# A change to a kernel

A Trainium2 kernel in raw Bass. Each change is traced through the code before it is run; then its result is given, and at the end why.

## The inputs

From the reference program:

~~~python
kernel_name = 'mk_gnn_preln_d4_gnn_r8_d9ea29'
~~~

The reference program's inputs, by name, type and shape:

~~~text
x: float32 [12500, 64]
src: int32 [200000]
dst: int32 [200000]
edge_attr_8: float32 [200000, 8]
L0_gnn_pp_W1: float32 [64, 64]
L0_gnn_pp_b1: float32 [64]
L0_gnn_pp_W2: float32 [64, 64]
L0_gnn_pp_b2: float32 [64]
L0_gnn_pi_W1: float32 [128, 64]
L0_gnn_pi_b1: float32 [64]
L0_gnn_pi_W2: float32 [64, 64]
L0_gnn_pi_b2: float32 [64]
L0_gnn_pi_W3: float32 [64, 512]
L0_gnn_ii_W1: float32 [64, 64]
L0_gnn_ii_b1: float32 [64]
L0_gnn_ii_W2: float32 [64, 64]
L0_gnn_ii_b2: float32 [64]
L1_gnn_W1: float32 [64, 64]
L1_gnn_W2: float32 [64, 64]
L1_gnn_W3: float32 [64, 64]
L3_gnn_eps: float32 []
L3_gnn_W1: float32 [64, 64]
L3_gnn_b1: float32 [64]
L3_gnn_W2: float32 [64, 64]
L3_gnn_b2: float32 [64]
~~~

## The kernel

This version passes the check below. Parts that the changes do not touch are left out, as marked.

~~~python
import itertools
import numpy as np
import concourse.bass as bass
from concourse import mybir
from contextlib import ExitStack
F32 = mybir.dt.float32
F16 = mybir.dt.float16
F8 = mybir.dt.float8e4
I32 = mybir.dt.int32
U8 = mybir.dt.uint8
ALU = mybir.AluOpType
ACT = mybir.ActivationFunctionType
AX = mybir.AxisListType
P = 128
# ... lines 15 to 22 left out
GT = TILES // GROUPS
GC = GT * P
BANKS = 4
BC = GC // BANKS
LO = 2048.0
# ... lines 28 to 34 stand in the diff
RUN = KP * UC
A_BYTES = BLOCKS_OF_UNITS * P * len(PARTS) * BU * RUN
SLOTS = 3
XT = 7
BD = 5
UB = -(-UC // BD)
BLOCKS = UD * UB
BQ = -(-BLOCKS // P)
PIECES = -(-BQ // 4)
FAR = 1 << 14
W = 64
ET = 8
HT = ET // 2
EG = ET * P
# ... lines 49 to 51 left out
ETILES = EGROUPS * ET
CT = HT + 1
# ... lines 54 to 58 left out
ROWS = -(-N_EDGES // P) + 1
COUNT_GROUPS = EGROUPS - 2
COUNTED = UD * UB
blocks_before = lambda g: COUNTED * min(max(g, 0), COUNT_GROUPS) // COUNT_GROUPS
# ... lines 63 to 73 stand in the diff
        self.eng, self.sem, self.start, self.n = eng, sem, start, 0
    def mark(self, ins):
        ins.then_inc(self.sem, 1)
        self.n += 1
# ... lines 78 to 98 left out
def build(nc, w, out):
# ... lines 100 to 105 left out
    messages = nc.dram_tensor("messages", (EP, D + 1), F32, kind="Internal").ap()
    rows16 = nc.dram_tensor("feature_rows", (NP, D), F32, kind="Internal").ap()
    irregular = nc.dram_tensor("irregular", (1, 1), I32, kind="Internal").ap()
    G = {"messages": messages, "rows": rows16, "irregular": irregular, "src": w["srcT"], "dst": w["dstT"], "dst_local": dst_local, "basis16": basis16}
    G["tables"] = [nc.dram_tensor(f"table_rows{i}", (NP, 2 * D), F16, kind="Internal").ap() for i in range(2)]
    A_units = A.rearrange("(b p s u x) -> b p s u x", p=P, s=len(PARTS), u=BU, x=RUN)
    with ExitStack() as ctx:
        sb = lambda n, s, d: ctx.enter_context(nc.sbuf_tensor(n, s, d))
        T = {}
# ... lines 115 to 118 left out
        T["iota_w"] = sb("iota_w", [P, P], F32)
# ... lines 120 to 146 left out
def prepare(nc, T, x, w, Us, Ud, dst_local, basis16, irregular):
    with ExitStack() as c:
        sb = lambda n, s, d: c.enter_context(nc.sbuf_tensor(n, s, d))
        ps = lambda n, s: c.enter_context(nc.psum_tensor(n, s, F32))
# ... lines 151 to 169 left out
        row_of, at = sb("row_of", [P, BQ], I32), sb("at", [P, BQ], I32)
# ... lines 171 to 200 left out
        ends = rec[:, :, :].rearrange("p q (e h) -> p q e h", h=2)
        base = samples[:, :].rearrange("p (g t) -> p g t", t=HT)[:, :, 0]
        S = {n: sem("p_" + n) for n in (
# ... lines 204 to 209 stand in the diff
        records = pairs.rearrange("(r n) -> r n", n=2)
        tiles_of = lambda i: slice(GT * (i // 4) + 4 * (i % 4), GT * (i // 4) + 4 * (i % 4) + COLS[i % 4] // P)
        inside = lambda i: 0 <= i < CHUNKS
        blk = c.enter_context(nc.Block())
        @blk.sync
        def _(sp):
            sp.dma_start(dT[:, :], w["dstT"]).then_inc(S["dT"], 16)
            by_tile = x[0:(TILES - 1) * P, :].rearrange("(k p) d -> p k d", p=P)
            for g in range(GROUPS):
                last = min((g + 1) * GT, TILES - 1)
                sp.dma_start(x_sb[:, g * GT:last, :], by_tile[:, g * GT:last, :]).then_inc(x_in[g], 16)
            sp.wait_ge(S["xinit"], 1)
            sp.dma_start(x_sb[0:TAIL, TILES - 1, :], x[(TILES - 1) * P:N_NODES, :]).then_inc(x_in[GROUPS - 1], 16)
            sp.dma_start(targets, w["dst_seq"][EG:2 * EG + EP + EG].rearrange("(p h e) -> p h e", h=4, e=EH)).then_inc(S["targets"], 16)
            sp.wait_ge(S["zrow"], 1)
            sp.dma_start(Ud[NP:NP + W, :], T["id_lo"][0:W, :].bitcast(F16).unsqueeze(1).to_broadcast([W, 2, P])).then_inc(S["st"], 16)
# ... lines 226 to 233 left out
            def store(i):
                sp.wait_ge(S["low"], i + 1)
                n = COLS[i % 4] // P
                for s, to in enumerate((Us, Ud[0:NP, :])):
                    sp.dma_start(to.rearrange("(k p) d -> p k d", p=P)[:, tiles_of(i), :], uv[i % 3][:, 0:n, s, :, :, :].rearrange("p k s h d -> p k (s h d)")).then_inc(S[f"st{i % 3}"], 16)
# ... lines 239 to 263 left out
        def _(pool):
            nc.gpsimd.iota(iota_i[:, 0:P], pattern=[[1, P]], base=0, channel_multiplier=0).then_inc(S["iotas"], 1)
            nc.gpsimd.iota(iota_i[:, P:P + 1], pattern=[[0, 1]], base=0, channel_multiplier=1).then_inc(S["iotas"], 1)
            nc.gpsimd.iota(iota_i[:, P + 1:P + 1 + BQ], pattern=[[P, BQ]], base=0, channel_multiplier=1).then_inc(S["iotas"], 1)
            nc.gpsimd.iota(pick_i[:, :, :, :], pattern=[[2, 4], [1, 2], [0, D]], base=0, channel_multiplier=0).then_inc(S["iotas"], 1)
            nc.gpsimd.iota(iota_c[:, :], pattern=[[1, TILES * BD]], base=0, channel_multiplier=0).then_inc(S["iotas"], 1)
            nc.gpsimd.memset(x_sb[:, TILES - 1, :], 0.0).then_inc(S["xinit"], 1)
            nc.gpsimd.memset(ident[:, :], 0.0).then_inc(S["id0"], 1)
            pool.wait_ge(S["id0"], 1)
            pool.affine_select(out=ident[:, :], in_=ident[:, :], compare_op=ALU.not_equal, fill=1.0,
                               base=0, pattern=[[-1, P]], channel_multiplier=1).then_inc(S["ident"], 1)
            for i in range(BP):
                pool.wait_ge(S["bas_hi"], i + 1)
                nc.gpsimd.tensor_tensor(bas[i % 2], bas[i % 2], bas16[i % 2][:, 0, :], ALU.subtract).then_inc(S["bas_rest"], 1)
            pool.wait_ge(S["chunk_at"], 1)
            pool.wait_ge(S["local"], 1)
            for q in range(BQ):
                pool.indirect_dma_start(rec[:, q, :], None, rows, bass.IndirectOffsetOnAxis(ap=row_of[:, q:q + 1], axis=0)).then_inc(S["chunk"], 16)
            pool.wait_ge(S["rec_at"], 1)
            for q in range(BQ):
                pool.indirect_dma_start(rec[:, q, :], None, records, bass.IndirectOffsetOnAxis(ap=at[:, q:q + 1], axis=0)).then_inc(S["rec"], 16)
        @blk.scalar
        def _(act):
# ... lines 287 to 332 left out
            def take_tables(i):
# ... lines 334 to 342 left out
                nc.scalar.copy(uv[i % 3][:, 0:n, 1, 0, :, :], v[:, :, 1, :].unsqueeze(2).to_broadcast(twice)).then_inc(S["tb_hi"], 1)
# ... lines 344 to 360 left out
            for i in range(2 * PIECES):
                act.wait_ge(S["turned"], i + 1)
                to = T["cell"] if i < PIECES else T["lane"]
                j = i % PIECES
                n = min(4, BQ - 4 * j) * P
                nc.scalar.copy(to[:, 512 * j:512 * j + n], (psA, psB)[i // 4 % 2][:, i % 4, 0:n]).then_inc(S["turned_ev"], 1)
        @blk.vector
        def _(dve):
# ... lines 369 to 386 left out
            nc.vector.tensor_copy(T["iota_w"][:, :], iota_i[:, 0:P])
# ... lines 388 to 406 left out
            def centre(g):
                dve.wait_ge(x_in[g], 32 if g == GROUPS - 1 else 16)
# ... lines 409 to 414 left out
            def scale(g):
# ... lines 416 to 419 left out
                nc.vector.scalar_tensor_tensor(out=hst[g % 2][:, :, :], in0=xc[:, :, :], scalar=0.0,
                                               in1=rstd.unsqueeze(2).to_broadcast(wide), op0=ALU.max, op1=ALU.mult).then_inc(S["h_ready"], 1)
                dve.wait_ge(S["h_ready"], g + 1)
            def lower(i):
# ... lines 424 to 434 left out
                nc.vector.tensor_scalar(uv[i % 3][:, 0:n, 1, 1, :, :], rest[i % 2][:, 0:n, 1, :].unsqueeze(2).to_broadcast(twice), LO, None, ALU.mult).then_inc(S["low"], 1)
# ... lines 436 to 459 left out
            nc.vector.tensor_tensor(local, targets, targets[:, :, 0].unsqueeze(2).to_broadcast([DP, 4, EH]), ALU.subtract).then_inc(S["local"], 1)
            for i in range(CHUNKS + 4):
# ... lines 462 to 464 left out
                if i % 4 == 3 and i // 4 + 2 < GROUPS:
                    find(2 * i + 1)
                    scale(i // 4 + 2)
                else:
                    find(2 * i + 1)
                find(2 * i + 2)
                if 2 * i + 1 == BQ:
                    ch(nc.vector.tensor_scalar(found[:, :], found[:, :], -1.0, 0.0, ALU.add, ALU.max))
                    nc.vector.tensor_scalar(row_of[:, :], found[:, :], float(ROWS - 1), None, ALU.min).then_inc(S["chunk_at"], 1)
                    nc.vector.tensor_copy(T["bases"][:, 2:2 + 2 * EGROUPS], base[0:1, :])
                if i == 9:
                    by_half = dT[:, :].rearrange("p (g t) -> p g t", t=HT)
                    nc.vector.memset(pairs_seen[:, :], 0.0)
                    nc.vector.memset(T["dloc"][:, 0, 0:1], -1.0)
                    nc.vector.tensor_tensor(T["dloc"][:, 1:, 0], by_half[:, 0:2 * EGROUPS - 1, HT - 1], base[:, 1:], ALU.subtract)
                    ch(nc.vector.tensor_tensor(T["dloc"][:, :, 1:], by_half, base.unsqueeze(2).to_broadcast([P, ETILES // HT, HT]), ALU.subtract))
                if i == 10:
                    ch(nc.vector.tensor_reduce(out=faults[:, 3:4], in_=T["dloc"][:, :, :].rearrange("p g t -> p (g t)"), op=ALU.max, axis=AX.X))
                    ch(nc.vector.tensor_scalar(faults[:, 3:4], faults[:, 3:4], W - 0.5, None, ALU.is_gt))
                    ch(nc.vector.scalar_tensor_tensor(out=faults[:, 3:4], in0=samples[:, HALF_0 * HT:HALF_0 * HT + 1], scalar=GATHER_FROM - 0.5, in1=faults[:, 3:4], op0=ALU.is_gt, op1=ALU.add))
                if i == 12:
                    dve.wait_ge(S["chunk"], 16 * BQ)
# ... lines 487 to 489 left out
                    nc.vector.scalar_tensor_tensor(out=at[:, :], in0=row_of[:, :], scalar=float(P), in1=found[:, :], op0=ALU.mult, op1=ALU.add).then_inc(S["rec_at"], 1)
# ... lines 491 to 503 left out
                if i == 16 + REACH:
                    ch(nc.vector.tensor_reduce(out=faults[:, 2:3], in_=pairs_seen[:, 0:near_by], op=ALU.add, axis=AX.X))
                    ch(nc.vector.tensor_scalar(faults[:, 2:3], faults[:, 2:3], 8.5, None, ALU.is_gt))
                    dve.wait_ge(S["rec"], 16 * BQ)
# ... lines 508 to 526 left out
        def _(pe):
            mm = nc.tensor.matmul
# ... lines 529 to 550 left out
                pe.sem_inc(S["passed"], 1)
# ... lines 552 to 554 left out
            def first_layer(i):
# ... lines 556 to 561 left out
                pe.sem_inc(S["passed"], 1)
                mm(psA[0:D, 2 + i % 2, 0:n], ppW1[:, :], hT[i % 2][:, 0:n], start=True, stop=True).then_inc(S["z1"], 1)
            def second_layer(i):
# ... lines 565 to 570 left out
                pe.sem_inc(S["passed"], 1)
                mm(psB[0:D, i % 2, 0:n], ppW2[:, :], t1T[i % 2][:, 0:n], start=True, stop=True).then_inc(S["z2"], 1)
# ... lines 573 to 578 left out
                pe.sem_inc(S["passed"], 1)
# ... lines 580 to 600 left out
            mm(psB[0:1, 3, 0:1], faults[:, 5:6], faults[:, 6:7], start=True, stop=True).then_inc(S["faultsum"], 1)
def edges(nc, T, A_units, Us, Ud, w, G):
    dst_seq, basis16 = w["dst_seq"], G["basis16"]
    with ExitStack() as c:
        sb = lambda n, s, d: c.enter_context(nc.sbuf_tensor(n, s, d))
        ps = lambda n, s: c.enter_context(nc.psum_tensor(n, s, F32))
# ... lines 607 to 625 left out
        ps_w = ps("ps_w", [P, 2, W])
        ps_c = two(ps, "ps_c", [P, 512])
        aggT = T["aggT"]
        S = {n: sem("e_" + n) for n in ("init rows_clear dst_in0 dst_in1 window_in0 window_in1 basis_in0 basis_in1 rows00 rows01 rows10 rows11 placed_from placed_to joined u_out copied z_done m_done tanh turned "
                                        "msg_out summed staged written lanes cells counted emptied kept0 kept1 passed").split()}
# ... lines 631 to 639 left out
        V = {n: sem("v_" + n) for n in "dve basis ends rows u u_out copied z m tanh turned msg stored back placed hot used taken".split()}
        blk = c.enter_context(nc.Block())
        def choose(eng, regular, general):
            flag = eng.value_load(G["irregular"], min_val=0, max_val=1)
# ... lines 644 to 647 left out
        def load_basis(eng, g, to, signal):
            eng.dma_start(to[0:2 * NB, :], basis16[:, bass.ds(g * EG, EG)]).then_inc(signal, 16)
# ... lines 650 to 655 left out
        def _(sp):
            sp.wait_ge(S["rows_clear"], 1)
            def regular(sp):
                def load_targets(g):
# ... lines 660 to 663 left out
                    sp.dma_start(dst_all[g % 2][:, :], G["dst_local"][g * EG:(g + 1) * EG].unsqueeze(0).to_broadcast([P, EG])).then_inc(S[f"dst_in{g % 2}"], 16)
                def load_window(g):
# ... lines 666 to 670 left out
                        sp.sem_inc(S["passed"], 1)
                    for h in range(2):
                        sp.dma_start(window[g % 2][:, h, :], Ud.rearrange("n (s d) -> (n s) d", s=2)[bass.ds(bases[h] * 2, 2 * W), :]).then_inc(S[f"window_in{g % 2}"], 16)
# ... lines 674 to 678 left out
                    sp.sem_inc(S["passed"], 1)
                    load_basis(sp, g, basis[g % 2], S[f"basis_in{g % 2}"])
                def write(g):
# ... lines 682 to 685 left out
                    for h in range(2):
                        if g or h:
                            sp.wait_ge(S["written"], 16 * (2 * g + h))
                        sp.sem_inc(S["passed"], 1)
                        sp.dma_start(aggT[:, bass.ds(bases[h], W)], stage[g % 2][:, h, :]).then_inc(S["written"], 16)
                def keep(g):
                    for unit_of in range(UD):
                        if UB * unit_of + UB - 1 in range(blocks_before(g), blocks_before(g + 1)):
                            sp.wait_ge(S["emptied"], UB * unit_of + UB)
                            sp.sem_inc(S["passed"], 1)
                            to = A_units[unit_of // BU, :, :, unit_of % BU, :]
                            sp.dma_start(to, unit[unit_of % 2][:, :, :].rearrange("p (s k) c -> p s (k c)", k=KP).bitcast(U8)).then_inc(S[f"kept{unit_of % 2}"], 16)
# ... lines 698 to 704 left out
                for q in range(2):
# ... lines 706 to 708 left out
                    sp.wait_ge(S[f"kept{q}"], 16 * (UD // 2))
                sp.wait_ge(S["written"], 32 * EGROUPS)
            def general(sp):
                with sp.Fori(0, EGROUPS) as g:
                    sp.wait_ge(V["z"], 8 * g)
                    sp.sem_inc(S["passed"], 1)
                    load_basis(sp, g, basis[0], V["basis"])
                    sp.wait_ge(V["msg"], g + 1)
                    sp.sem_inc(S["passed"], 1)
                    at = messages[bass.ds(g * EG, EG), :].rearrange("(t p) d -> p t d", p=P)
                    sp.dma_start(at, msg[0][:, :, :]).then_inc(V["stored"], 16)
                sp.wait_ge(V["stored"], 16 * EGROUPS)
                with sp.Fori(0, GROUPS) as group:
                    with sp.Fori(0, EGROUPS) as g:
                        n = group * EGROUPS + g
                        sp.wait_ge(V["used"], ET * n)
                        sp.sem_inc(S["passed"], 1)
                        at = messages[bass.ds(g * EG, EG), :].rearrange("(t p) d -> p t d", p=P)
                        sp.dma_start(msg[0][:, :, :], at).then_inc(V["back"], 16)
# ... lines 728 to 730 left out
        def _(pool):
            def regular(pool):
                for g in range(EGROUPS):
                    for i in range(ET):
                        h = i // HT
                        if i % HT == 0 and g >= 2:
                            pool.wait_ge(S["joined"], 2 * (g - 2) + h + 1)
                        at = g * ET + i
                        pool.indirect_dma_start(gathered[g % 2][:, i, :, :].rearrange("p s d -> p (s d)"), None, Us, bass.IndirectOffsetOnAxis(ap=T["plan"][:, at:at + 1], axis=0)).then_inc(S[f"rows{g % 2}{h}"], 16)
                for q in range(2):
                    for h in range(2):
                        pool.wait_ge(S[f"rows{q}{h}"], 16 * HT * (EGROUPS // 2))
            def general(pool):
                with pool.Fori(0, EGROUPS) as g:
                    pool.wait_ge(V["u"], 2 * g)
                    pool.sem_inc(S["passed"], 1)
                    pool.dma_start(ends[:, 0, :], G["src"][:, bass.ds(g * ET, ET)]).then_inc(V["ends"], 16)
                    pool.dma_start(ends[:, 1, :], G["dst"][:, bass.ds(g * ET, ET)]).then_inc(V["ends"], 16)
                    pool.wait_ge(V["ends"], 32 * g + 32)
                    pool.sem_inc(S["passed"], 1)
                    for end, nodes in enumerate((Us, Ud)):
                        for i in range(ET):
                            pool.indirect_dma_start(gathered[end][:, i, :, :].rearrange("p s d -> p (s d)"), None, nodes, bass.IndirectOffsetOnAxis(ap=ends[:, end, i:i + 1], axis=0)).then_inc(V["rows"], 16)
                pool.wait_ge(V["rows"], 32 * ET * EGROUPS)
            choose(pool, regular, general)
        @blk.scalar
        def _(act):
# ... lines 758 to 779 left out
                    act.sem_inc(S["passed"], 1)
# ... lines 781 to 787 left out
                    act.sem_inc(S["passed"], 1)
# ... lines 789 to 798 left out
                        act.sem_inc(S["passed"], 1)
# ... lines 800 to 821 left out
                    act.sem_inc(S["passed"], 1)
# ... lines 823 to 825 left out
        def _(dve):
            nc.vector.memset(basis[0][:, :], 0.0)
            nc.vector.memset(basis[1][:, :], 0.0).then_inc(S["rows_clear"], 1)
            def regular(dve):
# ... lines 830 to 843 left out
                def place_to(g):
# ... lines 845 to 850 left out
                    nc.vector.tensor_tensor(to_node[g % 2][:, :, :, :].rearrange("p h t w -> p (h t) w"), T["iota_w"][:, 0:W].unsqueeze(1).to_broadcast(shape), places, ALU.is_equal).then_inc(S["placed_to"], 1)
                def place_lanes(g):
# ... lines 853 to 859 left out
                    nc.vector.tensor_tensor(lane_hot[g % 2][:, 0:last - first, :], T["iota_n"][:, 0:P].unsqueeze(1).to_broadcast(shape), lanes, ALU.is_equal).then_inc(S["lanes"], 1)
# ... lines 861 to 904 left out
                    last = nc.vector.tensor_scalar(places[:, k * P:(k + 1) * P], T["iota_w"][:, :], float(k * P), None, ALU.add)
# ... lines 906 to 922 left out
        def _(pe):
            mm = nc.tensor.matmul
            def regular(pe):
                pe.wait_ge(S["init"], 1)
                def count(g, *shares):
                    if not inside(g):
                        return
                    for b in itertools.chain(*(blocks(g, i) for i in shares)):
# ... lines 931 to 935 left out
                        pe.sem_inc(S["passed"], 1)
                        mm(ps_c[b % 2][:, 0:TILES * BD], lane_hot[g % 2][:, b - blocks_before(g), :], cell_hot[b % UB][:, :], start=True, stop=True).then_inc(S["counted"], 1)
                def join(g, h):
# ... lines 939 to 943 left out
                    pe.wait_ge(S[f"rows{q}{h}"], 16 * HT * loads)
                    if g:
                        pe.wait_ge(S["u_out"], 2 * (g - 1) + h + 1)
                    pe.sem_inc(S["passed"], 1)
# ... lines 948 to 952 left out
                def copy_basis(g, *parts):
                    if not inside(g):
                        return
                    for n in parts:
# ... lines 957 to 960 left out
                        pe.sem_inc(S["passed"], 1)
                        mm(ps_b[n % 2][:, :], T["pick"][:, n % 4, :], basis[g % 2][:, 512 * (n // 4):512 * (n // 4) + 512], start=True, stop=True).then_inc(S["copied"], 1)
# ... lines 963 to 969 left out
                        pe.sem_inc(S["passed"], 1)
# ... lines 971 to 978 left out
                    pe.sem_inc(S["passed"], 1)
# ... lines 980 to 982 left out
                def add_up(g):
# ... lines 984 to 989 left out
                    pe.sem_inc(S["passed"], 1)
                    for h in range(2):
                        before = msg[g % 2][:, HT - 1, :] if h else msg[1 - g % 2][:, ET - 1, :]
# ... lines 993 to 1020 left out
            def general(pe):
                pe.wait_ge(V["dve"], 1)
                with pe.Fori(0, EGROUPS) as g:
                    pe.wait_ge(V["rows"], 32 * ET * (g + 1))
                    for h in range(2):
                        pe.wait_ge(V["z"], 8 * g)
                        pe.sem_inc(S["passed"], 1)
# ... lines 1028 to 1032 left out
                    for n in range(8):
                        if n >= 2:
                            pe.wait_ge(V["z"], 8 * g + n - 1)
                        pe.sem_inc(S["passed"], 1)
                        mm(ps_b[n % 2][:, :], T["pick"][:, n % 4, :], basis[0][:, 512 * (n // 4):512 * (n // 4) + 512], start=True, stop=True).then_inc(V["copied"], 1)
# ... lines 1038 to 1040 left out
                        pe.sem_inc(S["passed"], 1)
# ... lines 1042 to 1045 left out
                    pe.sem_inc(S["passed"], 1)
# ... lines 1047 to 1054 left out
                        pe.sem_inc(S["passed"], 1)
# ... lines 1056 to 1065 left out
def after_edges(nc, T):
    with ExitStack() as c:
        sb = lambda n, s, d: c.enter_context(nc.sbuf_tensor(n, s, d))
# ... lines 1069 to 1073 left out
        S = {n: sem("f_" + n) for n in "used read".split()}
        blk = c.enter_context(nc.Block())
        @blk.vector
        def _(dve):
            tiles = slice(HALF_0 * HT, (HALF_0 + HALVES) * HT)
            nc.vector.tensor_copy(T["gather_plan"][:, :], T["plan"][:, tiles])
            nc.vector.tensor_copy(T["gather_loc"][:, :].rearrange("p (g t) -> p g t", t=HT), T["dloc"][:, HALF_0:HALF_0 + HALVES, 1:])
            nc.vector.tensor_scalar(T["gather_at"][:, :], T["bases"][:, 2 + HALF_0:2 + HALF_0 + HALVES], MARGIN - GATHER_FROM, 0, ALU.add, ALU.max)
            with dve.Fori(0, GROUPS) as g:
                for b in range(2):
                    dve.wait_ge(S["used"], 2 * g + b + 1)
                    got = ps_x[:, b, 0:half * (D + 1)].rearrange("p (k d) -> p k d", k=half)
# ... lines 1086 to 1091 stand in the diff
                if b >= 2:
                    pe.wait_ge(S["read"], b - 1)
                for i in range(half):
                    at = (b * half + i) * P
                    last = nc.tensor.matmul(ps_x[:, b % 2, i * (D + 1):(i + 1) * (D + 1)], T["aggT"][:, at:at + P], W2e[:, :], start=True, stop=True)
                last.then_inc(S["used"], 1)
GCN, LIGHT, GIN = "gcn", "light", "gin"
KINDS = [GCN, GCN, GCN, LIGHT, LIGHT, LIGHT, GIN]
FOLDING = [n for n, k in enumerate(KINDS) if k != LIGHT]
NORMS = [2, 5]
DENSE = -(-GATHER_FROM // GC)
WIDTHS = [[BC] * BANKS] * (DENSE - 1) + [[BC, BC, GATHER_FROM - (DENSE - 1) * GC - 2 * BC]]
# ... lines 1104 to 1116 stand in the diff
    return window_steps(n) + halves_after(DENSE - 1, 3 + f)[0] + f
def half_step(n, i):
    folds_before = 0
    if n in FOLDING:
        folds_before = sum(i >= halves_after(DENSE - 1, 3 + f)[0] for f in range(FOLD_STEPS))
    return window_steps(n) + i + folds_before
def dense(nc, T, A_units, w, out, G):
    with ExitStack() as c:
        sb = lambda n, s, d: c.enter_context(nc.sbuf_tensor(n, s, d))
# ... lines 1126 to 1136 left out
        t98 = hb[:, :, :].rearrange("p k d -> p (k d)")[:, 0:TILES]
        WHL = [sb(f"WHL{i}", [P, D], F32) for i in range(3)]
        IHL, G1HL = (sb(n, [P, D], F32) for n in ("IHL", "G1HL"))
        g1b, eps1 = sb("g1b", [D, 1], F32), sb("eps1", [P, 1], F32)
# ... lines 1141 to 1147 stand in the diff
        ps_t = c.enter_context(nc.psum_tensor("ps_t", [P, 2, 512], F32))
        ps_w = [c.enter_context(nc.psum_tensor(f"ps_w{i}", [P, 512], F32)) for i in range(2)]
        S = {n: sem("d_" + n) for n in "w w0 wready deg1 deg2 dve var root input a_free own stored windows stepped freed sums agg_out post read hidden hidden_out ones cleared normed scaled passed".split()}
        a_in = [sem(f"d_a_in{i}") for i in range(SLOTS)]
        rows_in = [sem(f"d_rows{i}") for i in range(ROW_SLOTS)]
# ... lines 1153 to 1155 left out
        far_rows = rows[:, :, :, :].rearrange("p s t d -> p (s t d)").bitcast(F32)[:, 0:XT * D].rearrange("p (i d) -> p i d", d=D)
        ring_bytes = ring[:, :, :].rearrange("p s x -> p (s x)")
        hot = [ring_bytes[:, 2 * GC * i:2 * GC * (i + 1)].bitcast(F16) for i in range(XT)]
        V = {n: sem("g_" + n) for n in "table ends rows known gathered placed hot used last".split()}
# ... lines 1160 to 1168 left out
        blk = c.enter_context(nc.Block())
        @blk.sync
        def _(sp):
            sp.wait_ge(S["w0"], 1)
            for i, n in enumerate(("gcn_W1T", "gcn_W2T", "gcn_W3T")):
                for p0 in (0, D):
                    sp.dma_start(WHL[i][p0:p0 + D, :], w[n]).then_inc(S["w"], 16)
            for p0 in (0, D):
                sp.dma_start(G1HL[p0:p0 + D, :], w["gin_W1T"]).then_inc(S["w"], 16)
            sp.dma_start(g1b[:, :], w["gin_b1"]).then_inc(S["w"], 16)
            sp.dma_start(eps1[:, :], w["gin_eps"].to_broadcast([P, 1])).then_inc(S["w"], 16)
            sp.dma_start(G2[0:D, :], w["gin_W2T"]).then_inc(S["w"], 16)
            sp.dma_start(G2[D:D + 1, :], w["gin_b2"]).then_inc(S["w"], 16)
            flag = sp.value_load(G["irregular"], min_val=0, max_val=1)
            def load(n, g):
                banks = len(WIDTHS[g])
                last = 2 * banks
                for j in range(3 * banks):
                    if j < SLOTS:
                        sp.wait_ge(S["sums"], sums_before(n, g) + (j + 1 - SLOTS))
                    elif j < last + SLOTS:
                        sp.wait_ge(S["a_free"], frees_before(n, g) + (j + 1 - SLOTS))
                    else:
                        sp.wait_ge(S["sums"], sums_before(n, g) + (j + 1 - SLOTS - last))
                    sp.sem_inc(S["passed"], 1)
                    size = WIDTHS[g][j % banks] // UC * RUN
                    block = A_units[BANKS * g + j % banks, :, j // banks, :, :].rearrange("p u x -> p (u x)")
                    sp.dma_start(ring[:, j % SLOTS, 0:size], block[:, 0:size]).then_inc(a_in[j % SLOTS], 16)
            with sp.If(flag < 1):
                for n in range(LAYERS):
                    for g in range(DENSE):
                        load(n, g)
            with sp.Else():
                for n in range(LAYERS):
                    sp.wait_ge(S["input"], GROUPS * (n + 1))
                    sp.sem_inc(S["passed"], 1)
                    sp.dma_start(G["rows"].rearrange("(k p) d -> p k d", p=P), table[n % 2][:, :, :].bitcast(F32)).then_inc(V["table"], 16)
            for g in range(GROUPS):
                sp.wait_ge(S["input"], GROUPS * LAYERS + g + 1)
                k0, k1 = g * GT, min((g + 1) * GT, TILES - 1)
                sp.dma_start(out[k0 * P:k1 * P, :].rearrange("(k p) d -> p k d", p=P), x_sb[:, k0:k1, :]).then_inc(S["w"], 16)
            sp.dma_start(out[(TILES - 1) * P:N_NODES, :], x_sb[0:TAIL, TILES - 1, :]).then_inc(S["w"], 16)
            sp.wait_ge(S["w"], 16 * (12 + GROUPS + 1))
        @blk.gpsimd
        def _(pool):
            flag = pool.value_load(G["irregular"], min_val=0, max_val=1)
            def gather_edges(n, g):
                pool.wait_ge(V["table"], 16 * (n + 1))
                with pool.Fori(0, GSTEPS) as e:
                    pool.wait_ge(V["used"], (GROUPS * n + g) * GSTEPS + e)
                    pool.sem_inc(S["passed"], 1)
# ... lines 1220 to 1223 left out
                    for i in range(XT):
                        pool.indirect_dma_start(far_rows[:, i, :], None, G["rows"], bass.IndirectOffsetOnAxis(ap=ends[:, 0, i:i + 1], axis=0)).then_inc(V["rows"], 16)
                    pool.wait_ge(V["rows"], 16 * XT * e + 16 * XT)
                    pool.sem_inc(V["gathered"], 1)
                pool.sem_inc(S["passed"], 1)
                pool.dma_reset()
                pool.sem_clear(V["rows"])
                pool.sem_clear(V["ends"])
            def gather_halves(n):
                pool.wait_ge(S["stored"], 16 * GROUPS * (n + 1))
                for i in range(HALVES):
                    s = i % ROW_SLOTS
                    if i >= ROW_SLOTS:
                        pool.wait_ge(S["stepped"], half_step(n, i - ROW_SLOTS) + 1)
                    elif n:
                        pool.wait_ge(S["stepped"], window_steps(n))
                    pool.sem_inc(S["passed"], 1)
                    for t in range(HT):
                        at = HT * i + t
                        pool.indirect_dma_start(rows[:, s, t, :], None, G["tables"][n % 2], bass.IndirectOffsetOnAxis(ap=T["gather_plan"][:, at:at + 1], axis=0)).then_inc(rows_in[s], 16)
            for g in range(GROUPS):
                tiles = slice(g * GT, (g + 1) * GT)
# ... lines 1246 to 1249 left out
                nc.gpsimd.tensor_tensor(hb[:, :, :], h[:, tiles, :], inv1[:, tiles].unsqueeze(2).to_broadcast(wide), ALU.mult).then_inc(S["scaled"], 1)
# ... lines 1251 to 1256 left out
            with pool.If(flag < 1):
                for n in range(LAYERS):
                    gather_halves(n)
                for s in range(ROW_SLOTS):
                    pool.wait_ge(rows_in[s], 16 * HT * rows_before(LAYERS, s))
# ... lines 1262 to 1265 left out
                        pool.sem_inc(S["passed"], 1)
        @blk.scalar
        def _(act):
            flag = act.value_load(G["irregular"], min_val=0, max_val=1)
# ... lines 1270 to 1279 left out
                        act.sem_inc(S["passed"], 1)
                        rows_of = G["tables"][n % 2].rearrange("(k p) d -> p k d", p=P)
                        act.dma_start(rows_of[:, g * GT:(g + 1) * GT, :], table[n % 2][:, g * GT:(g + 1) * GT, :]).then_inc(S["stored"], 16)
                    act.sem_inc(S["passed"], 1)
# ... lines 1284 to 1286 left out
            def take_far(n, at, to, width):
                act.wait_ge(S["freed"], 2 + window_steps(n + 1))
                nc.scalar.copy(agg[:, to:to + width], far_agg[:, at:at + width]).then_inc(S["agg_out"], 1)
# ... lines 1290 to 1305 left out
                    act.sem_inc(S["passed"], 1)
# ... lines 1307 to 1335 left out
        def _(dve):
# ... lines 1337 to 1352 left out
            def norm(g, to, n):
                dve.sem_inc(S["passed"], 1)
                ch(centre_and_scale(nc, ch, x_sb[:, at_group(g), :], xc[:, :, :], sq[:, :, :], small, to, S["var"], S["root"], n))
# ... lines 1356 to 1359 left out
            for t in (*WHL, G1HL):
                nc.vector.tensor_scalar(t[D:P, :], t[D:P, :], 1.0 / LO, None, ALU.mult)
            ch(nc.vector.tensor_scalar(eps1[:, :], eps1[:, :], 1.0, None, ALU.add))
            dve.sem_inc(S["wready"], 1)
# ... lines 1364 to 1370 stand in the diff
                    nc.vector.tensor_scalar(places[:, k * P:(k + 1) * P], T["iota_w"][:, :], float(k * P), None, ALU.add).then_inc(V["placed"], 1)
            dve.sem_inc(S["passed"], 1)
            def place_edges(n, g):
                with dve.Fori(0, GSTEPS) as e:
# ... lines 1375 to 1381 left out
            def split_own(n, g):
                v = h[:, at_group(g), :]
                to = own[:, g // DENSE * GT:g // DENSE * GT + GT, :]
# ... lines 1385 to 1387 left out
                split(nc, ch, v, to, sq[:, :, :]).then_inc(S["own"], 1)
                dve.wait_ge(S["own"], own_before(n, g) + 1)
            def add_half(n, i):
                step = half_step(n, i)
                at = dve.value_load(T["gather_at"][0:1, i:i + 1], min_val=0, max_val=GATHER_COLS - W)
                dve.wait_ge(S["stepped"], step + 1)
                dve.wait_ge(S["freed"], 2 + step)
                there = far_agg[:, bass.ds(at, W)]
                nc.vector.tensor_tensor(there, there, ps_w[step % 2][:, 0:W], ALU.add).then_inc(S["freed"], 1)
            def add_fold(n, f):
                step = fold_step(n, f)
                dve.wait_ge(S["stepped"], step + 1)
# ... lines 1400 to 1415 stand in the diff
            def got(n, g, b):
                dve.wait_ge(S["post"], 2 * (GROUPS * n + g) + (b + 1))
                return ps_t[:, b, 0:half * D].rearrange("p (k d) -> p k d", k=half)
            def factor(inv, g, b):
                return inv[:, g * GT + b * half:g * GT + (b + 1) * half].unsqueeze(2).to_broadcast([P, half, D])
# ... lines 1421 to 1425 left out
            def gcn(n, g, to):
                rectified(n, g)
                ch(nc.vector.tensor_copy(h[:, at_group(g), :], hb[:, :, :]))
                split(nc, ch, scaled(hb[:, :, :], inv1, g), to, sq[:, :, :]).then_inc(S["input"], 1)
            def gcn_last(n, g, to):
# ... lines 1431 to 1435 left out
                split(nc, ch, scaled(hb[:, :, :], inv2, g), to, sq[:, :, :]).then_inc(S["input"], 1)
# ... lines 1437 to 1443 left out
            def light(n, g, to):
                light_sum(n, g)
                split(nc, ch, scaled(hb[:, :, :], inv2, g), to, sq[:, :, :]).then_inc(S["input"], 1)
            def light_last(n, g, to):
                light_sum(n, g)
                norm(g, h[:, at_group(g), :], 2 * GROUPS + g + 1)
                split(nc, ch, h[:, at_group(g), :], to, sq[:, :, :]).then_inc(S["input"], 1)
            def gin(n, g, to):
                for b in range(2):
                    tiles = slice(g * GT + b * half, g * GT + (b + 1) * half)
                    last = nc.vector.tensor_tensor(x_sb[:, tiles, :], got(n, g, b), x_sb[:, tiles, :], ALU.add)
# ... lines 1455 to 1458 left out
            def take_output(n, g):
                to = table[(n + 1) % 2][:, at_group(g), :]
                body = {GCN: gcn_last if n in NORMS else gcn, LIGHT: light_last if n in NORMS else light, GIN: gin}[KINDS[n]]
                body(n, g, to)
# ... lines 1463 to 1468 stand in the diff
                        split_own(n, g)
                        if g == DENSE - 1:
                            split_own(n, DENSE)
# ... lines 1472 to 1477 stand in the diff
                        take_output(n - 1, DENSE)
                    with dve.If(flag < 1):
                        add_windows(n, g)
                    with dve.Else():
                        place_edges(n, g)
                        if g == DENSE - 1:
                            place_edges(n, DENSE)
                    dve.sem_inc(S["passed"], 1)
            take_output(LAYERS - 1, DENSE - 1)
            take_output(LAYERS - 1, DENSE)
        @blk.tensor
        def _(pe):
            mm = nc.tensor.matmul
            pe.sem_inc(S["sums"], BANKS)
            flag = pe.value_load(G["irregular"], min_val=0, max_val=1)
            def add_edges(G_, e, first=False, final=False):
# ... lines 1494 to 1496 left out
                pe.sem_inc(S["passed"], 1)
                for i in range(XT):
                    for b in range(BANKS):
                        last = mm(ps_a[:, b, 0:BC], far_rows[:, i, :].bitcast(F16), hot[i][:, BC * b:BC * b + BC], start=first and i == 0, stop=final and i == XT - 1)
                last.then_inc(V["used"], 1)
            def fold_bank(n, g, b, width):
                if b == 0:
                    pe.wait_ge(S["own"], own_before(n, g) + 1)
                    pe.sem_inc(S["passed"], 1)
                at = BC * b
                while at < BC * b + width:
                    t = at // P
                    end = min((t + 1) * P, BC * b + width)
                    mm(ps_a[:, b, at - BC * b:end - BC * b], own[:, g // DENSE * GT + t, :], id16[:, at - t * P:end - t * P], start=False, stop=False)
# ... lines 1511 to 1522 stand in the diff
                if f == 0:
                    pe.wait_ge(S["own"], own_before(n, DENSE) + 1)
                pe.wait_ge(S["freed"], step + 1)
                pe.sem_inc(S["passed"], 1)
                for i in range(FOLD_TILES):
                    t = GATHER_FROM // P - (DENSE - 1) * GT + f * FOLD_TILES + i
                    last = mm(ps_w[step % 2][:, i * P:(i + 1) * P], own[:, t, :], id16[:, :], start=True, stop=True)
                last.then_inc(S["stepped"], 1)
            def blocks(n, g, chunks):
                banks = len(WIDTHS[g])
                for j in chunks:
# ... lines 1534 to 1538 left out
                    elif k0 == 0 and n:
                        pe.wait_ge(S["agg_out"], BANKS * (GROUPS * (n - 1) + DENSE - 1) + (b + 1 if b < 3 else 0))
                    pe.sem_inc(S["passed"], 1)
                    if n in FOLDING and k1 == TILES:
                        fold_bank(n, g, b, width)
                    far = list(halves_after(g, j))
                    for k in range(k0, k1):
# ... lines 1546 to 1552 stand in the diff
                        cells = ring[:, s, 0:width // UC * RUN].rearrange("p (u k c) -> p u k c", u=width // UC, c=UC)[:, :, k - k0, :].bitcast(F8)
                        last = mm(ps_a[:, b, 0:width].rearrange("p (u c) -> p u c", c=UC), table[n % 2][:, k, :], cells, start=(k == 0), stop=(k == TILES - 1))
                    last.then_inc(S["sums" if k1 == TILES else "a_free"], 1)
                    if far:
# ... lines 1557 to 1563 left out
                pe.sem_inc(S["passed"], 1)
# ... lines 1565 to 1569 left out
            def hidden(b):
                mm(ps_t[0:D, b % 2, 0:BC], G1HL[:, :], agg[:, BC * b:BC * b + BC], start=True, stop=True).then_inc(S["hidden"], 1)
# ... lines 1572 to 1575 left out
                        pe.sem_inc(S["passed"], 1)
# ... lines 1577 to 1581 left out
                    pe.sem_inc(S["passed"], 1)
                    output(n)
            def output(n):
                for t in range(GT):
                    o = ps_t[:, t // half, (t % half) * D:(t % half + 1) * D]
                    at = slice(t * P, (t + 1) * P)
# ... lines 1588 to 1630 left out
                        pe.sem_inc(V["last"], 1)
# ... lines 1632 to 1639 left out
    after = (P - 1) * SPAN + KW - N_EDGES
# ... lines 1641 to 1647 left out
def lay_out(x, src, dst, edge_attr_8, **w):
# ... lines 1649 to 1651 left out
    tiles = lambda a, v: flat(np.concatenate([a, np.full(pad, v, np.int32)]).reshape(ETILES, P).T)
# ... lines 1653 to 1678 left out
~~~

## The check

Each version is built for the chip and then run in the instruction-level simulator with its race detector on. The run must end, and the outputs must be finite and agree with the reference within bounds. A version can fail by a data race, a semaphore race, a deadlock, NaN or inf, wrong values, a read of memory that it has not written, or a refusal by the build. The simulator fills memory that was never written with NaN and refuses most reads of bytes that still belong to an earlier tile.

## Change 1, to the kernel above

~~~diff
--- before.py
+++ after.py
@@ -28,7 +28,7 @@
 UC = 64
 UNITS = NP // UC
 BU = BC // UC
-UD = 160
+UD = 156
 BLOCKS_OF_UNITS = -(-UD // BU)
 PARTS = [(0, 33), (33, 66), (66, 98)]
 KP = PARTS[0][1]
@@ -63,11 +63,11 @@
 MOST_BLOCKS = -(-COUNTED // COUNT_GROUPS)
 GATHER_FROM = UD * UC
 GATHER_TILES = TILES - GATHER_FROM // P
-HALF_0 = 317
+HALF_0 = 309
 HALVES = -(-N_EDGES // EH) - HALF_0
 MARGIN = 64
 GATHER_COLS = MARGIN + GATHER_TILES * P + W
-ROW_SLOTS = 7
+ROW_SLOTS = 14
 LAYERS = 7
 class Chain:
     def __init__(self, eng, sem, start=0):
@@ -204,6 +204,7 @@
             "keys srcT dT bas0 bas1 bas_hi bas_rest bas_lo bas_out0 bas_out1 targets local kept zrow w w0 iotas id0 ident dve wts wtsdone cab base basebc sampled h_ready tp tp_ev z1 z1_ev z2 z2_ev "
             "tb tb_hi tb_lo low st st0 st1 st2 xinit var root eps chunk_at chunk rec_at rec cell lane turned turned_ev faults faultsum fault_out w2e w2e0 passed".split())}
         x_in = [sem(f"p_x{g}") for g in range(GROUPS)]
+        T["spent"] = x_in + list(S.values())
         n_weights = 15
         pairs = w["pairs"]
         rows = pairs.rearrange("(r n) -> r n", n=2 * P)
@@ -1086,6 +1087,10 @@
                     at = bass.ds(g * GT + b * half, half)
                     nc.vector.tensor_tensor(x_sb[:, at, :], x_sb[:, at, :], got[:, :, 0:D], ALU.add)
                     nc.vector.tensor_copy(deg[:, at], got[:, :, D]).then_inc(S["read"], 1)
+        @blk.gpsimd
+        def _(pool):
+            for used_up in T["spent"]:
+                pool.sem_clear(used_up)
         @blk.tensor
         def _(pe):
             for b in range(2 * GROUPS):
@@ -1104,13 +1109,19 @@
 LAYER_SUMS = sum(len(v) for v in WIDTHS)
 LAYER_FREES = 2 * LAYER_SUMS
 LAYER_CHUNKS = 3 * LAYER_SUMS
-HALVES_AFTER = [[0] * 9 + [2] * 3] + [[0] * 3 + [1] * 4 + [2] * 5] * (DENSE - 2) + [[0] * 3 + [2] * 6]
-FOLD_TILES = 3
+HALVES_AFTER = [[0] * 9 + [2] * 3] + [[2, 0, 0] + [1] * 4 + [2] * 5] * (DENSE - 2) + [[2, 0, 0] + [2] * 5 + [0]]
+MOST_HALVES = max(sum(v) for v in HALVES_AFTER)
+FOLD_TILES = 4
 FOLD_STEPS = GATHER_TILES // FOLD_TILES
-assert sum(sum(v) for v in HALVES_AFTER) == HALVES and HALVES % 2 == 0 and FOLD_STEPS == 6
+assert sum(sum(v) for v in HALVES_AFTER) == HALVES and HALVES % 2 == 0 and FOLD_STEPS == 5
 def halves_after(g, j):
     done = sum(sum(v) for v in HALVES_AFTER[:g]) + sum(HALVES_AFTER[g][:j])
     return range(done, done + HALVES_AFTER[g][j])
+def window_of(i):
+    for g in range(DENSE):
+        before = halves_after(g, 0).start
+        if i < before + sum(HALVES_AFTER[g]):
+            return i - before
 def window_steps(n):
     return HALVES * n + FOLD_STEPS * sum(m < n for m in FOLDING)
 def fold_step(n, f):
@@ -1141,7 +1152,7 @@
         G2 = sb("G2", [D + 1, D], F32)
         own = sb("own", [P, 2 * GT, 2 * D], F16)
         id16 = sb("id16", [P, P], F16)
-        to_window = sb("to_window", [P, HALVES * HT, W], F8)
+        to_window = sb("to_window", [P, MOST_HALVES * HT, W], F8)
         rows = sb("rows", [P, ROW_SLOTS, HT, 2 * D], F16)
         far_agg = sb("far_agg", [P, GATHER_COLS], F32)
         ps_a = c.enter_context(nc.psum_tensor("ps_a", [P, BANKS, 512], F32))
@@ -1364,7 +1375,8 @@
             flag = dve.value_load(G["irregular"], min_val=0, max_val=1)
             def place_windows(i):
                 some, tiles = [P, 2 * HT, W], slice(HT * i, HT * i + 2 * HT)
-                nc.vector.tensor_tensor(to_window[:, tiles, :], T["iota_w"][:, 0:W].unsqueeze(1).to_broadcast(some),
+                to = HT * window_of(i)
+                nc.vector.tensor_tensor(to_window[:, to:to + 2 * HT, :], T["iota_w"][:, 0:W].unsqueeze(1).to_broadcast(some),
                                         T["gather_loc"][:, tiles].unsqueeze(2).to_broadcast(some), ALU.is_equal, saturate=False).then_inc(S["windows"], 1)
             with dve.If(flag > 0):
                 for k in range(GT):
@@ -1400,16 +1412,17 @@
                 dve.wait_ge(S["freed"], 2 + step)
                 there = far_agg[:, MARGIN + f * FOLD_TILES * P:MARGIN + (f + 1) * FOLD_TILES * P]
                 nc.vector.tensor_tensor(there, there, ps_w[step % 2][:, 0:FOLD_TILES * P], ALU.add).then_inc(S["freed"], 1)
+            def place_group(g):
+                at = halves_after(g, 0).start
+                for i in range(at, at + sum(HALVES_AFTER[g]), 2):
+                    place_windows(i)
             def add_windows(n, g):
                 if g == 0:
                     nc.vector.memset(far_agg[:, :], 0.0).then_inc(S["cleared"], 1)
                     dve.wait_ge(S["cleared"], n + 1)
-                if n == 0:
-                    at = halves_after(g, 0)[0:0].start
-                    for i in range(at, at + sum(HALVES_AFTER[g]), 2):
-                        place_windows(i)
-                for j in range(len(HALVES_AFTER[g])):
-                    if g == DENSE - 1 and n in FOLDING and j >= 3:
+                    place_group(g)
+                for j in range(1 if g else 0, len(HALVES_AFTER[g])):
+                    if g == DENSE - 1 and n in FOLDING and 3 <= j < 3 + FOLD_STEPS:
                         add_fold(n, j - 3)
                     for i in halves_after(g, j):
                         add_half(n, i)
@@ -1463,6 +1476,9 @@
                 dve.wait_ge(S["input"], GROUPS * (n + 1) + g + 1)
             for n in range(LAYERS):
                 for g in range(DENSE):
+                    if g:
+                        with dve.If(flag < 1):
+                            place_group(g)
                     if n in FOLDING:
                         dve.wait_ge(S["sums"], sums_before(n, g))
                         dve.sem_inc(S["passed"], 1)
@@ -1472,6 +1488,10 @@
                         if n == LAYERS - 1 and g == 0:
                             nc.vector.memset(rT[D:D + 1, :], 1.0).then_inc(S["ones"], 1)
                     if g:
+                        with dve.If(flag < 1):
+                            for i in halves_after(g, 0):
+                                add_half(n, i)
+                        dve.sem_inc(S["passed"], 1)
                         take_output(n, g - 1)
                     elif n:
                         take_output(n - 1, DENSE - 1)
@@ -1511,12 +1531,12 @@
                     at = end
             def sum_half(n, i):
                 step, s = half_step(n, i), i % ROW_SLOTS
-                pe.wait_ge(S["windows"], i // 2 + 1)
+                pe.wait_ge(S["windows"], HALVES // 2 * n + i // 2 + 1)
                 pe.wait_ge(rows_in[s], 16 * HT * (rows_before(n, s) + i // ROW_SLOTS + 1))
                 pe.wait_ge(S["freed"], step + 1)
                 pe.sem_inc(S["passed"], 1)
                 for t in range(HT):
-                    last = mm(ps_w[step % 2][:, 0:W], rows[:, s, t, :], to_window[:, HT * i + t, :], start=(t == 0), stop=(t == HT - 1))
+                    last = mm(ps_w[step % 2][:, 0:W], rows[:, s, t, :], to_window[:, HT * window_of(i) + t, :], start=(t == 0), stop=(t == HT - 1))
                 last.then_inc(S["stepped"], 1)
             def fold_far(n, f):
                 step = fold_step(n, f)
@@ -1546,7 +1566,7 @@
                         if g == 0 and b == 0 and (k % GT == 0 or k == k0):
                             pe.wait_ge(S["input"], GROUPS * n + k // GT + 1)
                         if k == k0 + KP // 2:
-                            if g == DENSE - 1 and n in FOLDING and j >= 3:
+                            if g == DENSE - 1 and n in FOLDING and 3 <= j < 3 + FOLD_STEPS:
                                 fold_far(n, j - 3)
                             if len(far) == 2:
                                 sum_half(n, far[0])
~~~

### Trace

1. The hunks in order.
- `UD` goes 160 to 156. It feeds `BLOCKS_OF_UNITS`, `BLOCKS`, `BQ`, `PIECES`, `COUNTED`, `GATHER_FROM`, `WIDTHS`.
- `HALF_0` goes 317 to 309 and `ROW_SLOTS` 7 to 14: `HALVES`, `rows`, `rows_in`.
- `T["spent"]` keeps prepare's semaphores. A gpsimd stream in `after_edges` clears them.
- `HALVES_AFTER`, `MOST_HALVES`, `FOLD_TILES` 4, `FOLD_STEPS` 5, and `window_of`.
- `to_window` shrinks to one group. `place_windows` writes at `HT * window_of(i)`.
- `place_group` runs in every layer. `add_windows` starts at j = 1 for g > 0, and the j = 0 halves are added before `take_output`.
- `sum_half` waits for `HALVES // 2 * n + i // 2 + 1` and reads through `window_of`. `fold_far` is limited to 3 <= j < 8.

2. Dense constants. Do the new tables agree with each other? The dropped assert gave `GATHER_TILES` of 18 or more for six steps of three tiles, so `TILES` = 80 + 18 = 98 (10240/128 = 80). With `FOLD_STEPS` 5 of 4 tiles, `GATHER_TILES` = 98 - 78 = 20. With 7 groups of 14 tiles, `GC` = 1792 and `BC` = 448. `DENSE` = ceil(9984/1792) = 6, as before. The last bank width is 9984 - 8960 - 896 = 128, two units of 64. Halves: 6 + 4·16 + 12 = 82. Before they were 6 + 4·14 + 12 = 74, and `HALF_0` moved by 8. The assert holds.

3. Folding width. `ps_w[step % 2][:, i * P:(i + 1) * P]` with i up to 3 ends at column 512, exactly the 2 KiB bank of `ps_w` `[P, 512]`. On the DVE, `there` ends at 64 + 5·512 = 2624, inside `GATHER_COLS` = 64 + 2560 + 64 = 2688. The fold starts at own tile 78 - 70 = 8 and ends at 27, inside the 28 tiles of `own`. `fold_step(n, 4)` takes `halves_after(5, 7)[0]`, and entry 7 of the last row is 2, so the range is not empty.

4. Is `to_window` overwritten while TensorE still reads it? `place_group(g)` comes after every `add_half` of group g - 1 on the DVE, and each waits `dve.wait_ge(S["stepped"], step + 1)`, attached to the last matmul of that half. Matmuls complete in program order. For g = 0 of the next layer, the previous layer's last half was waited for likewise. Read side: 41 increments per layer; layer 1, i = 0 waits for 42, which is layer 1's first placement. The middle group has 16 halves, so `window_of` goes 0 to 15 and writes in pairs stay inside 64 tiles. Both directions close.

5. Space. `to_window` falls from 74·4·64 = 18944 bytes to 4096. `rows` gains seven slots of 4·128·2 = 1024 bytes, so 7168, and `far_agg` gains 1024. The net is a decrease.

6. The j = 0 halves. DVE order for g >= 1: `place_group`, `split_own` if folding, two `add_half`, then `take_output(n, g - 1)`. PE reaches `sum_half` in chunk 0 of group g. The order of PE's outputs against its blocks stands in lines left out, so a cycle there cannot be ruled out or shown.

7. The semaphore clears. All streams of the prepare Block come before those of `after_edges`. Whether the handles were released and reused depends on the `sem` helper, in lines left out, so this stays undecided.

8. Prepare now, since `UD` reaches it. `UB` = ceil(64/5) = 13. Old: `BLOCKS` = 160·13 = 2080, 2080/128 = 16.25, `BQ` = 17, `PIECES` = 5. New: 156·13 = 2028, 2028/128 = 15.84, `BQ` = 16, `PIECES` = 4. `row_of`, `at`, the third iota and the gathers scale with `BQ`. Does any line depend on the parity of `BQ`?

9. The DVE loop holds `if 2 * i + 1 == BQ:` inside `for i in range(CHUNKS + 4)`. With 17 it fires at i = 8. With 16 the left side takes 1, 3, ..., 15, 17 and never 16. So the branch is never emitted. It contains the clamp of `found`, the write of `row_of`, `.then_inc(S["chunk_at"], 1)`, and the copy into `T["bases"][:, 2:2 + 2 * EGROUPS]`.

10. Who waits on it? Pool does: `pool.wait_ge(S["chunk_at"], 1)` before the first indirect gather, which reads `row_of`. No other printed line increments `chunk_at` or writes `row_of`. In the passing code the branch is the natural single producer. Pool therefore stops with `chunk_at` = 0.

11. What follows? At i = 12 the DVE executes `dve.wait_ge(S["chunk"], 16 * BQ)`, that is 256, and only Pool's stopped gathers raise `chunk`. The DVE stops, `rec_at` never rises, and the later chunk work that Scalar, PE and SP wait for never comes. The prepare Block cannot end.

12. Could something fail earlier? The build sees no illegal shape: `T["bases"][:, 2:2 + 2 * EGROUPS]` and `row_of` merely lack a writer, and their readers in the stuck path are behind the waits (Pool's gather) or in later Blocks. The DVE read of `row_of` for `rec_at` also follows the `chunk` wait. So unwritten memory is not read before the stop. `after_edges` and the dense code are never reached, so steps 6 and 7 cannot come first at run time.

13. Weighing. The windows, folds and row slots close where their lines are printed. The parity of `BQ` is certain on every schedule: Pool waits on `chunk_at` for ever and the DVE waits on `chunk`. The remaining doubt is an unseen second producer or a build refusal over the semaphore clears. The forecast is a hang in prepare.

Verdict before the run: it deadlocks (chance of passing: 3 in 100).

### Result

The version deadlocked.

~~~text
DeadlockException: Deadlock detected!
simulate(): machine quiescent with 5 timeline(s) still parked — deadlock:
  The program has branches, so an instruction said to be still to come may never run.
  Core 0: PL is stuck at I-226 (EventSemaphore, just before kernel.py:282): p_chunk_at (Sem145) is 0 and must be >= 1. Nothing found on this core adds to it.
  Core 0: SP is stuck at I-130 (DMACopy, kernel.py:239): p_low (Sem136) is 9 and must be >= 10. DVE I-1031 (TensorScalarPtr, kernel.py:436) would add 1, but comes 7 instructions after I-1019, where DVE is stuck; 18 more instructions would add to it.
  Core 0: PE is stuck at I-1537 (EventSemaphore, just before kernel.py:582): p_tb_lo (Sem135) is 9 and must be >= 10. DVE I-1027 (TensorTensor, kernel.py:433) would add 1, but comes 5 instructions after I-1019, where DVE is stuck; 18 more instructions would add to it.
  Core 0: ACT is stuck at I-556 (EventSemaphore, just before kernel.py:343): p_tb (Sem133) is 11 and must be >= 12. PE I-1539 (Matmult, kernel.py:582) would add 1, but comes 2 instructions after I-1537, where PE is stuck; 16 more instructions would add to it.
  Core 0: DVE is stuck at I-1019 (EventSemaphore, just before kernel.py:489): p_chunk (Sem146) is 0 and must be >= 256. PL I-229 (DMACopy, kernel.py:282) would add 16, but comes 2 instructions after I-226, where PL is stuck; 15 more instructions would add to it.
~~~

## Trying a fix

Steps 8 to 11 found this fault. `UD` at 156 makes `BQ` 16, which `2 * i + 1` never equals: PL stands at `p_chunk_at` 0 of 1, and DVE at `p_chunk` 0 of 256. The stops at `p_low` 9, `p_tb_lo` 9 and `p_tb` 11 follow.

~~~diff
--- before.py
+++ after.py
@@ -470,5 +470,5 @@
                     find(2 * i + 1)
                 find(2 * i + 2)
-                if 2 * i + 1 == BQ:
+                if i == BQ // 2:
                     ch(nc.vector.tensor_scalar(found[:, :], found[:, :], -1.0, 0.0, ALU.add, ALU.max))
                     nc.vector.tensor_scalar(row_of[:, :], found[:, :], float(ROWS - 1), None, ALU.min).then_inc(S["chunk_at"], 1)
~~~

For `BQ` 17 and 16 alike the branch is emitted once, at i = 8, after `find(17)` and `find(18)`, and before the wait at i = 12. So `chunk_at` rises and 16 gathers bring `chunk` to 256. The risks left are faults that the stop hid: likely waits in left-out lines for eight turned pieces before the last matmul in `psB`, the order of early halves against outputs, and the semaphore clears. They make a pass probable, not certain. Chance of passing: 73 in 100.

The patched version passed the check.

The run confirms that the branch, emitted once at i = 8, brings the missing `chunk_at`, and that the program then ends with outputs within bounds; it was not run on a chip. The patch cures the fault and gives up no part of the change and no overlap. The forecast's waits before the last matmul in `psB` were a guess at left-out lines. The body of `find` is left out too, so the printed lines do not show that `found` is complete at i = 8 for `BQ` 16; only the pass speaks for that. The pass shows no fault there, nor in the waits before that matmul, the early halves or the clears, none of which was tested alone.

## Why change 1 failed

The rule comes from the code: a branch emitted by `if 2 * i + 1 == BQ:` exists only for an odd `BQ`. The odd value that `UD` 160 gave was all that protected the line in the passing kernel. A chip would hang too: a semaphore wait that no instruction satisfies is the unsatisfiable wait that the Trainium skill's page on debugging hangs names (not run).

The trace in hindsight. The forecast before the first run was right. Steps 8 and 9 decided it by recomputing `BQ` and testing the parity of the condition; steps 10 and 11 followed the missing increment to Pool and DVE, and they hold. Step 10 took the branch as the single producer from printed lines only, with some left out; "Nothing found on this core adds to it" settles that. Step 2 drew `TILES` = 98 from an assert that allows 18 to 20 gather tiles, so the assert alone does not give it; the name `t98`, sliced to `TILES`, supports the value, and the parity of `BQ` does not rest on it. Steps 6 and 7 left open the order of PE's outputs and the reuse of the cleared semaphores, because lines are left out. The patched version keeps those changes and passes, so the check finds no fault there; that settles nothing about a chip.

To carry over. When a size constant changes, recompute every count derived from it and evaluate each build-time equality test on a loop index, such as `2 * i + 1 == BQ`, for the new value. A test that is never met silently removes its writes and its semaphore increments while the waits remain.
